# A change to a kernel

A Trainium2 kernel in raw Bass. Each change is traced through the code before it is run; then its result is given, and at the end why.

## The inputs

From the reference program:

~~~python
kernel_name = 'mk_xattn_ffn_d1_seqx_r8_af38a8'
~~~

The reference program's inputs, by name, type and shape:

~~~text
x: float32 [16, 256, 128]
ctx_1024: float32 [16, 1601, 128]
L0_xattn_q_w: float32 [128, 128]
L0_xattn_q_b: float32 [128]
L0_xattn_k_w: float32 [128, 128]
L0_xattn_k_b: float32 [128]
L0_xattn_v_w: float32 [128, 128]
L0_xattn_v_b: float32 [128]
L0_xattn_o_w: float32 [128, 128]
L0_xattn_o_b: float32 [128]
L0_ffn_router_w: float32 [8, 128]
L0_ffn_w1: float32 [8, 128, 512]
L0_ffn_w2: float32 [8, 512, 128]
~~~

## The kernel

This version passes the check below. Parts that the changes do not touch are left out, as marked.

~~~python
from contextlib import ExitStack
import numpy as np
import concourse.bass as bass
from concourse import mybir
F32 = mybir.dt.float32
F32R = mybir.dt.float32r
BF16 = mybir.dt.bfloat16
I32 = mybir.dt.int32
U32 = mybir.dt.uint32
ALU = mybir.AluOpType
ACT = mybir.ActivationFunctionType
AX = mybir.AxisListType.X
P = 128
BATCHES = 16
TOKENS = 256
CONTEXT = 1601
DIM = 128
HEADS = 16
HD = DIM // HEADS
BLOCK = 64
TILES = TOKENS // P
GROUPS = HEADS // 4
UNITS = GROUPS * TILES
EXPERTS = 8
HIDDEN = 512
ALL = BATCHES * TOKENS
CAPACITY = int(1.25 * ALL * 2 / EXPERTS) + 1
QUEUE = 1344
INIT_P = 64
INIT_R = QUEUE // INIT_P
USED = 1284
ROW = DIM + 2
EPS = 1e-5
MASKED = -1e30
FAR = float(1 << 20)
PARTS = 3
PAIRS = 6
FLAG_ROW = PAIRS * HD
MAX_ROWS = FLAG_ROW + 1
CONST_ROWS = P - FLAG_ROW
MASK_ROW = 64
KEY_TILE = [0, 0, 1, 2]
CHUNKS = [512, 512, USED - 1024]
FC = HIDDEN // P
IDENT, COSQ, SINQ, COSK, SINK = 0, P, P + TOKENS, P + 2 * TOKENS, P + 3 * TOKENS
EXPERT = P + 4 * TOKENS
LIMIT = EXPERT + 8
START = LIMIT + 8
TOK = START + 8
CONSTS = TOK + 2
WQ, WQR, WK, WKR, WV, WO, WR = (n * DIM for n in range(7))
WEIGHTS = WR + EXPERTS
def build(nc, x, ctx_in, weights, col_bias, row_bias, consts, consts16, q_rows, k_rows, w1, w2, out):
    scr_q = nc.dram_tensor("q_scratch", [2, MASK_ROW, HEADS * TOKENS], BF16).ap()
    scr_k = nc.dram_tensor("k_scratch", [2, FLAG_ROW, HEADS * TOKENS], BF16).ap()
    scr_m = nc.dram_tensor("maxima_scratch", [2, 2, 2, 16 * P], BF16).ap()
    queues = nc.dram_tensor("queues", [EXPERTS * QUEUE + 2 * ALL, ROW], F32).ap()
    es = ExitStack()
    with es:
        def sb(name, shape, dt=F32):
            return es.enter_context(nc.sbuf_tensor(name, shape, dt))
        def two(name, shape, dt=F32):
            return [sb(f"{name}{n}", shape, dt) for n in range(2)]
        def sem(name):
            return es.enter_context(nc.semaphore(name))
        bank = [es.enter_context(nc.psum_tensor(f"bank{n}", [P, 512], F32)) for n in range(8)]
# ... lines 67 to 70 left out
        rbias = sb("rbias", [P, DIM])
# ... lines 72 to 99 left out
        ctxT = sb("ctxT", [P, TOKENS])
        xres = two("xres", [P, TILES, DIM])
        x1 = two("x1", [P, TILES, DIM])
        stats2 = sb("stats2", [P, TILES, 6])
        mv2 = sb("mv2", [P, TILES, 2])
        var2 = sb("var2", [P, TILES])
        rstd2 = sb("rstd2", [P, TILES])
        rows = two("rows", [P, 2, TILES, ROW])
        base = two("base", [P, TILES, DIM])
        xn2T = sb("xn2T", [P, TOKENS])
# ... lines 110 to 119 left out
        picked = sb("picked", [P, 2, TILES, EXPERTS])
        index = two("index", [P, 2 * TILES], I32)
        mask_rows = sb("mask_rows", [P, 3, TOKENS], BF16)
        empty = sb("empty", [INIT_P, INIT_R, ROW])
# ... lines 124 to 136 left out
        with ExitStack() as packs:
            def pack_buffers(name, shape):
                return [packs.enter_context(nc.sbuf_tensor(f"{name}{n}", shape, BF16)) for n in range(2)]
# ... lines 140 to 143 left out
        S = {}
        for name in """consts_in masks_in pack_rows_in masks_made vbias_mm obias_s x_in c_in init_made spare_made init_out dump_out v_ones counted half_set
            stats1_s mv1_s var1_s rstd1_s xn1_s xt_mm xct_s q_mm k_mm roped_q roped_k qk_s part1 rest_s part2 part3
            scr_w packed0 packed1 packed2 packed3 a_mm max_s mparts mt_mm mt_s mscr_w m_packed0 m_packed1 v_mm v_s b_mm prob_s pv_mm csb_s
            ct_mm rec_s norm_s ctxt_mm ctxt_s y_mm xr_in xrb_s x1_s stats2_s mv2_s var2_s rstd2_s xn2_s
            rowcopy_s base_s tok_s base_out0 base_out1 xn2t_mm xn2t_s logit_mm top_s exp_gate gate_s both_s prefix_mm ranked
            router indexed past_dve past_pool past_sp scattered0 scattered1
            xs_in vacant_s tags_s w_in w_hi w_lo xt2_mm xt_hi xt_lo up_mm silu_s h_hi h_lo down_mm yt_s yt_mm ys_s added0 added1 added2""".split():
            S[name] = sem(name)
        block = es.enter_context(nc.Block())
        def after(eng, name, per, batch, n=None):
            n = per if n is None else n
            if isinstance(batch, int):
                if batch >= BATCHES:
                    batch, n = BATCHES - 1, per
                if batch * per + n <= 0:
                    return
            eng.wait_ge(S[name], batch * per + n)
        def after_same(eng, name, per, par, pair, ahead):
            n = pair + (par + ahead) // 2
            if not isinstance(n, int) or n >= 0:
                eng.wait_ge(S[f"{name}{(par + ahead) % 2}"], n * per + per)
        CONST_LOADS = 5 * 16
        PACK_ROWS = 6 * 16
        ROUTER = 11
        def apart(eng, name):
            eng.sem_inc(S[name], 1)
        def on(batch):
            return not isinstance(batch, int) or 0 <= batch < BATCHES
        FIRST, LOOP, END, LAST = -4, 2, 10, 18
        def steps(eng, body):
            for k in range(FIRST, LOOP):
                body(k, k % 2, k // 2)
            with eng.Fori(0, (END - LOOP) // 2) as n:
                body(n * 2 + LOOP, 0, n + LOOP // 2)
                body(n * 2 + (LOOP + 1), 1, n + LOOP // 2)
            for k in range(END, LAST):
                body(k, k % 2, k // 2)
        EX_LOOP, EX_END = 1, 7
        def experts(eng, body):
            body(0, 0)
            with eng.Fori(0, (EX_END - EX_LOOP) // 2) as n:
                body(n * 2 + EX_LOOP, 1)
                body(n * 2 + (EX_LOOP + 1), 0)
            body(7, 1)
        NCH = len(CHUNKS)
        def chunk_done(eng, name, per, e, c, n=None):
            n = per if n is None else n
            v = (e * NCH + c) * per + n
            if isinstance(e, int) and v <= 0:
                return
            eng.wait_ge(S[name], v)
        def added_all(eng, e):
            for c in range(NCH):
                eng.wait_ge(S[f"added{c}"], e * (16 * len(tiles_of(c))))
        def tiles_of(c):
            return [(4 * c + t, t * P, min(P, CHUNKS[c] - t * P)) for t in range(-(-CHUNKS[c] // P))]
        @block.sync
        def _(sp):
            def load_x(j, par):
                if not on(j):
                    return
                after(sp, "xn1_s", 2, j - 2)
                apart(sp, "past_sp")
                after(sp, "stats1_s", 2, j - 1)
                apart(sp, "past_sp")
                sp.dma_start(xin[par][:], x[j, :, :].rearrange("(t p) c -> p t c", p=P)).then_inc(S["x_in"], 16)
            def load_context(j, par):
                if not on(j):
                    return
                after(sp, "xt_mm", 1, j - 1)
                apart(sp, "past_sp")
                sp.dma_start(cin[par][:], ctx_in[j, 0:TOKENS, :].rearrange("(t p) c -> p t c", p=P)).then_inc(S["c_in"], 16)
# ... lines 217 to 220 left out
            sp.dma_start(cbias[:], col_bias).then_inc(S["consts_in"], 16)
            sp.dma_start(rbias[:], row_bias.unsqueeze(0).to_broadcast([P, DIM])).then_inc(S["consts_in"], 16)
            sp.dma_start(cst16[:], consts16).then_inc(S["consts_in"], 16)
            sp.dma_start(mask_rows[MASK_ROW:P, 0, :], q_rows[MASK_ROW - FLAG_ROW:, :]).then_inc(S["masks_in"], 16)
            sp.dma_start(mask_rows[MASK_ROW:P, 1:3, :], k_rows[MASK_ROW - FLAG_ROW:, :, :]).then_inc(S["masks_in"], 16)
            load_x(1, 1)
            for n in range(2):
                sp.dma_start(scr_q[n, FLAG_ROW:MASK_ROW, :].rearrange("r (h t) -> r h t", h=HEADS),
                             q_rows[0:MASK_ROW - FLAG_ROW, :].unsqueeze(1).to_broadcast(
                                 [MASK_ROW - FLAG_ROW, HEADS, TOKENS])).then_inc(S["pack_rows_in"], 16)
                for v in range(2):
                    sp.dma_start(k_pack[n][FLAG_ROW:MASK_ROW, v, :, :],
                                 k_rows[0:MASK_ROW - FLAG_ROW, v, :].unsqueeze(1).to_broadcast(
                                     [MASK_ROW - FLAG_ROW, HEADS, TOKENS])).then_inc(S["pack_rows_in"], 16)
            def empty_queues(first, last):
                for e in range(first, last):
                    sp.dma_start(queues[e * QUEUE:(e + 1) * QUEUE, :].rearrange("(p r) c -> p r c", p=INIT_P),
                                 empty[:]).then_inc(S["init_out"], 16)
            load_context(1, 1)
# ... lines 240 to 243 left out
            REST_OF_QUEUES = [(2, 4), (4, 6), (6, 7), (7, 8)]
            def parts_out(j, par, s):
# ... lines 246 to 248 left out
                if s == 0:
# ... lines 250 to 254 left out
                    for part, at, times in ((0, 0, 3), (1, 3, 2), (2, 5, 1)):
                        sp.dma_start(to[:, at:at + times, :],
                                     parts[:, part, 0, :].unsqueeze(1).to_broadcast([P, times, TOKENS])
                                     ).then_inc(S["scr_w"], 16)
                else:
                    for at, run in ((0, 3), (3, 2), (5, 1)):
                        sp.dma_start(to[:, at:at + run, :], parts[:, 0:run, 1, :]).then_inc(S["scr_w"], 16)
            def pack(j, par, quarter):
                if not on(j):
                    return
                if quarter == 0:
                    after(sp, "scr_w", 96, j)
                    apart(sp, "past_sp")
                after(sp, "b_mm", UNITS, j - 2, 2 * quarter + 2)
                apart(sp, "past_sp")
                hs = slice(4 * quarter, 4 * quarter + 4)
                cs = slice(4 * quarter * TOKENS, (4 * quarter + 4) * TOKENS)
                sp.dma_start(q_pack[par][0:MASK_ROW, hs, :].rearrange("p h t -> p (h t)"), scr_q[par, :, cs]
                             ).then_inc(S[f"packed{quarter}"], 16)
                sp.dma_start(k_pack[par][0:FLAG_ROW, :, hs, :].rearrange("p v h t -> p v (h t)"),
                             scr_k[par, :, cs].unsqueeze(1).to_broadcast([FLAG_ROW, 2, 4 * TOKENS])
                             ).then_inc(S[f"packed{quarter}"], 16)
            def maxima_out(j, par, half):
                if not on(j):
                    return
                after(sp, "mt_s", 2, j, half + 1)
                apart(sp, "past_sp")
                after(sp, f"m_packed{half}", 16, j - 2)
                sp.dma_start(scr_m[par, half].rearrange("s (r q) -> (s r) q", q=P), maxT[half][:]).then_inc(S["mscr_w"], 16)
            def maxima_in(j, par, half):
                if not on(j):
                    return
                after(sp, "mscr_w", 32, j, 16 * half + 16)
                sp.dma_start(q_pack[par][MAX_ROWS:MAX_ROWS + 2, 8 * half:8 * half + 8, :].rearrange("p h t -> p (h t)"),
                             scr_m[par, half]).then_inc(S[f"m_packed{half}"], 16)
            def body(k, par, pair):
                other = 1 - par
                if isinstance(k, int) and k == -2:
                    sp.wait_ge(S["pack_rows_in"], PACK_ROWS)
                pack(k + 1, other, 3)
                parts_out(k + 2, par, 0)
                parts_out(k + 2, par, 1)
                maxima_out(k, par, 1)
                maxima_in(k, par, 1)
                pack(k + 2, par, 0)
                if not (isinstance(k, int) and k == FIRST):
                    if not (isinstance(k, int) and k == FIRST + 1):
                        load_context(k + 4, par)
                    load_x(k + 5, other)
                maxima_out(k + 1, other, 0)
                pack(k + 2, par, 1)
                if on(k - 2):
                    after(sp, "base_s", 1, k - 2)
                    sp.dma_start(out[bass.ds((k - 2) * TOKENS, TOKENS), :].rearrange("(t p) c -> p t c", p=P),
                                 base[par][:]).then_inc(S[f"base_out{par}"], 16)
                maxima_in(k + 1, other, 0)
                if on(k):
                    after(sp, "x1_s", 1, k - 2)
                    apart(sp, "past_sp")
                    after(sp, "xrb_s", 1, k - 1)
                    apart(sp, "past_sp")
                    sp.dma_start(xres[par][:], x[k, :, :].rearrange("(t p) c -> p t c", p=P)).then_inc(S["xr_in"], 16)
                pack(k + 2, par, 2)
                if isinstance(k, int) and -2 <= k < LOOP:
                    empty_queues(*REST_OF_QUEUES[k + 2])
            steps(sp, body)
            def load_expert(e, par):
                if isinstance(e, int) and e >= EXPERTS:
                    return
                if not isinstance(e, int) or e >= 2:
                    sp.wait_ge(S["tags_s"], (e - 1) * 4)
                    apart(sp, "past_sp")
                chunk_done(sp, "xt2_mm", 1, e - 1, 0)
                apart(sp, "past_sp")
                start = e * QUEUE
                sp.dma_start(xs[par][:, 0:10, :],
                             queues[bass.ds(start, 10 * P), :].rearrange("(p t) c -> p t c", t=10)).then_inc(S["xs_in"], 16)
                sp.dma_start(xs[par][0:USED - 10 * P, 10, :],
                             queues[bass.ds(start + 10 * P, USED - 10 * P), :]).then_inc(S["xs_in"], 16)
            def load_weights(e, par):
                if isinstance(e, int) and e >= EXPERTS:
                    return
                if not isinstance(e, int) or e >= 2:
                    sp.wait_ge(S["w_lo"], (e - 1) * 2)
                    apart(sp, "past_sp")
                if not isinstance(e, int) or e >= 1:
                    sp.wait_ge(S["w_hi"], e * 2)
                    apart(sp, "past_sp")
                sp.dma_start(w1raw[par][:], w1[e, :, :]).then_inc(S["w_in"], 16)
                sp.dma_start(w2raw[par][:], w2[e, :, :].rearrange("(c f) h -> f c h", f=P)).then_inc(S["w_in"], 16)
            load_weights(0, 0)
            for n in range(2):
                sp.wait_ge(S[f"scattered{n}"], BATCHES // 2 * 2 * TILES * 16)
            load_expert(0, 0)
            def body2(e, par):
                load_weights(e + 1, 1 - par)
                load_expert(e + 1, 1 - par)
# ... lines 352 to 354 left out
            for n in range(2):
                sp.wait_ge(S[f"base_out{n}"], 16 * BATCHES // 2)
            added_all(sp, EXPERTS)
        @block.tensor
        def _(pe):
            def mm(o, l, r, start=True, stop=True):
                return nc.tensor.matmul(o, l, r, start=start, stop=stop)
            ab, bb, cb = bank[0:2], bank[2:4], bank[4]
            m0, m1, m2 = bank[5:8]
            def readers(k, *waits):
                for name, per, batch, n in (waits if isinstance(k, int) else waits[-1:]):
                    after(pe, name, per, batch, n)
            def in_turn(n, this, before):
                return before[n:] + this[:n]
            def m0_read(k, n):
                readers(k, *in_turn(n, [("v_s", 1, k + 1, 1), ("norm_s", 2, k - 1, 1), ("roped_q", 2, k + 3, 2),
                                        ("ranked", 1, k - 2, 1)],
                                    [("v_s", 1, k, 1), ("norm_s", 2, k - 2, 1), ("roped_q", 2, k + 2, 2),
                                     ("ranked", 1, k - 3, 1)]))
            def m1_read(k, n):
                readers(k, *in_turn(n, [("mt_s", 2, k, 2), ("xct_s", 1, k + 3, 1), ("norm_s", 2, k - 1, 2),
                                        ("mt_s", 2, k + 1, 1), ("ctxt_s", 1, k - 1, 1)],
                                    [("mt_s", 2, k - 1, 2), ("xct_s", 1, k + 2, 1), ("norm_s", 2, k - 2, 2),
                                     ("mt_s", 2, k, 1), ("ctxt_s", 1, k - 2, 1)]))
            def m2_read(k, n):
                readers(k, *in_turn(n, [("xn2t_s", 1, k - 2, 1), ("indexed", 2, k - 2, 2), ("roped_k", 2, k + 3, 2),
                                        ("x1_s", 1, k - 1, 1)],
                                    [("xn2t_s", 1, k - 3, 1), ("indexed", 2, k - 3, 2), ("roped_k", 2, k + 2, 2),
                                     ("x1_s", 1, k - 2, 1)]))
# ... lines 384 to 428 left out
            def values(k, par):
                j = k + 1
                if on(j):
                    m0_read(k, 0)
                    after(pe, "xct_s", 1, j)
                    for a in range(3):
                        last = mm(m0[:, a * P:(a + 1) * P], xcT[1 - par][:, TOKENS + BLOCK * a:TOKENS + BLOCK * a + P],
                                  wts[:, WV:WV + DIM])
                    last.then_inc(S["v_mm"], 1)
            def maxima_across(k, j, half, n):
                if on(j):
                    m1_read(k, n)
                    after(pe, "mparts", 4, j, 2 * half + 2)
                    nc.tensor.transpose(m1[0:32, 0:64].bitcast(BF16),
                                        max_parts[half][:].rearrange("p s h i -> p (s h i)"), ident16
                                        ).then_inc(S["mt_mm"], 1)
            def inputs_across(k, par):
                j = k + 3
                if on(j):
                    m1_read(k, 1)
                    after(pe, "xn1_s", 2, j)
                    after(pe, "c_in", 16, j)
                    for t in range(TILES):
                        nc.tensor.transpose(m1[:, t * P:(t + 1) * P], xn1[1 - par][:, t, :], ident)
                    for t in range(TILES):
                        last = nc.tensor.transpose(m1[:, (2 + t) * P:(3 + t) * P], cin[1 - par][:, t, :], ident)
                    last.then_inc(S["xt_mm"], 1)
            def project(k, par, m, w, wr, cols, name, free, n):
                if on(k + 3):
                    free(k, n)
                    after(pe, "xct_s", 1, k + 3)
                    mm(m[:, 0:TOKENS], wts[:, w:w + DIM], xcT[1 - par][:, cols:cols + TOKENS])
                    mm(m[:, TOKENS:2 * TOKENS], wts[:, wr:wr + DIM], xcT[1 - par][:, cols:cols + TOKENS]
                       ).then_inc(S[name], 1)
            def context_across(k, par, t):
                j = k - 1
                if on(j):
                    (m0_read if t == 0 else m1_read)(k, 1 + t)
                    after(pe, "csb_s", 2, j)
                    for g in range(GROUPS):
                        last = nc.tensor.transpose((m0, m1)[t][:, g * P:(g + 1) * P],
                                                   csb[1 - par][:, g, t * P:(t + 1) * P], ident)
                    last.then_inc(S["ct_mm"], 1)
            def body(k, par, pair):
                if isinstance(k, int) and k == -1:
                    pe.wait_ge(S["obias_s"], 1)
                for u in range(UNITS):
                    scores_by_key(k, par, u)
# ... lines 477 to 532 left out
            pe.wait_ge(S["consts_in"], CONST_LOADS)
            mm(cb[:, 0:DIM], cbias[:, 4:5].to_broadcast([P, P]), wts[:, WO:WO + DIM]).then_inc(S["vbias_mm"], 1)
            steps(pe, body)
            up, downs, xt, yt = bank[0:4], (bank[4], bank[7]), bank[5], bank[6]
            def rows_across(e, par, c):
                c0 = e * NCH + c
                if c == 0:
                    if isinstance(e, int) and e >= EXPERTS:
                        return
                    pe.wait_ge(S["xs_in"], e * 32 + 32)
                chunk_done(pe, "xt_hi", 1, e, c - 1)
                chunk_done(pe, "xt_lo", 1, e, c - 1)
                for t, col, n in tiles_of(c):
                    last = nc.tensor.transpose(xt[:, col:col + n], xs[par][0:n, t, 0:DIM], ident[0:n, 0:n])
                last.then_inc(S["xt2_mm"], 1)
            def hidden(e, par, c, sp_):
                n = CHUNKS[c]
                chunk_done(pe, "xt_lo", 1, e, c)
                if c == 0:
                    pe.wait_ge(S["w_lo"], 2 * e + 2)
                for f in range(FC):
                    chunk_done(pe, "h_hi", FC, e, c - 1, f + 1)
                    for i, (a, b) in enumerate(((0, 0), (1, 0), (0, 1))):
                        last = mm(up[f][:, 0:n], w1p[par][:, a, f * P:(f + 1) * P], xTp[sp_][:, b, 0:n], i == 0, i == 2)
                    last.then_inc(S["up_mm"], 1)
            def out_of_hidden(e, par, c, sp_):
                n = CHUNKS[c]
                down = downs[sp_]
                chunk_done(pe, "yt_s", 1, e, c - 2)
                for f in range(FC):
                    chunk_done(pe, "h_lo", FC, e, c, f + 1)
                    for i, (a, b) in enumerate(((0, 0), (1, 0), (0, 1))):
                        last = mm(down[:, 0:n], w2p[par][:, a, f, :], hidp[sp_][:, b, f, 0:n],
                                  f == 0 and i == 0, f == FC - 1 and i == 2)
                last.then_inc(S["down_mm"], 1)
            def results_across(e, c, sp_):
                chunk_done(pe, "yt_s", 1, e, c)
                chunk_done(pe, "ys_s", 1, e, c - 1)
                for t, col, n in tiles_of(c):
                    last = nc.tensor.transpose(yt[0:n, (col // P) * DIM:(col // P + 1) * DIM], yT[sp_][:, col:col + n], ident)
                last.then_inc(S["yt_mm"], 1)
# ... lines 574 to 590 left out
            def e_par(par):
                return par * NCH
# ... lines 593 to 600 left out
        def _(act):
            bb, cb = bank[2:4], bank[4]
            m0, m1, m2 = bank[5:8]
            def exponentials(k, par, u):
                if not on(k):
                    return
                after(act, "b_mm", UNITS, k, u + 1)
                after(act, "pv_mm", UNITS, k, u - 1)
                nc.scalar.activation(probs[u % 2][:], bb[u % 2][:], ACT.Exp).then_inc(S["prob_s"], 1)
            def copy_sums(j, par, p):
                if not on(j):
                    return
                after(act, "pv_mm", UNITS, j, 4 * p + 4)
                after(act, "ct_mm", 2, j - 2)
                nc.scalar.copy(csb[par][:, 2 * p:2 * p + 2, :].rearrange("p g t -> p (g t)"), cb[:]).then_inc(S["csb_s"], 1)
            def copy_maxima(j, half):
                if not on(j):
                    return
                after(act, "mt_mm", 2, j, half + 1)
                after(act, "mscr_w", 32, j - 1, 16 * half + 16)
                nc.scalar.copy(maxT[half][:], m1[0:32, 0:64].bitcast(BF16)).then_inc(S["mt_s"], 1)
            def body(k, par, pair):
                copy_maxima(k, 1)
                exponentials(k, par, 0)
                if isinstance(k, int) and k == -1:
                    act.wait_ge(S["v_ones"], 4)
                if on(k + 1):
                    after(act, "v_mm", 1, k + 1)
                    after(act, "pv_mm", UNITS, k - 1)
                    nc.scalar.copy(v_sb[1 - par][:, :, :, 0:HD],
                                   m0[:, 0:3 * P].rearrange("p (a h c) -> p a h c", a=3, c=HD)).then_inc(S["v_s"], 1)
                copy_sums(k - 1, 1 - par, 1)
                exponentials(k, par, 1)
                if on(k + 3):
                    after(act, "xt_mm", 1, k + 3)
                    after(act, "v_mm", 1, k + 1)
                    nc.scalar.copy(xcT[1 - par][:], m1[:]).then_inc(S["xct_s"], 1)
                exponentials(k, par, 2)
                if on(k - 2):
                    after(act, "xn2t_mm", 1, k - 2)
                    after(act, "logit_mm", 1, k - 3)
                    nc.scalar.copy(xn2T[:], m2[:, 0:TOKENS]).then_inc(S["xn2t_s"], 1)
                if on(k - 2):
                    after(act, "xn2_s", 2, k - 2)
                    nc.scalar.copy(rows[par][:, 1, :, 0:DIM], rows[par][:, 0, :, 0:DIM]).then_inc(S["rowcopy_s"], 1)
                exponentials(k, par, 3)
                copy_maxima(k + 1, 0)
                exponentials(k, par, 4)
                copy_sums(k, par, 0)
                if on(k - 2):
                    after(act, "top_s", 1, k - 2)
                    nc.scalar.activation(ediff[:], diff[:], ACT.Exp).then_inc(S["exp_gate"], 1)
                exponentials(k, par, 5)
                if on(k - 1):
                    after(act, "ctxt_mm", 1, k - 1)
                    after(act, "y_mm", 1, k - 2)
                    nc.scalar.copy(ctxT[:], m1[:, 0:TOKENS]).then_inc(S["ctxt_s"], 1)
                exponentials(k, par, 6)
                if on(k + 3):
                    after(act, "qk_s", 1, k + 3)
                    after(act, "scr_w", 96, k + 2)
                    nc.scalar.copy(parts[:, 0, :, :], qk[:]).then_inc(S["part1"], 1)
                exponentials(k, par, 7)
                if on(k + 3):
                    after(act, "rest_s", 1, k + 3)
                    nc.scalar.copy(parts[:, 1, :, :], rest[:]).then_inc(S["part2"], 1)
            steps(act, body)
            up, downs, xt = bank[0:4], (bank[4], bank[7]), bank[5]
            def split_rows(e, c, s):
                if isinstance(e, int) and e >= EXPERTS:
                    return
                chunk_done(act, "xt2_mm", 1, e, c)
                chunk_done(act, "up_mm", FC, e, c - 2)
                nc.scalar.copy(xTp[s][:, 0, 0:CHUNKS[c]], xt[:, 0:CHUNKS[c]]).then_inc(S["xt_hi"], 1)
            def split_weights(e, par):
                if isinstance(e, int) and e >= EXPERTS:
                    return
                act.wait_ge(S["w_in"], 32 * e + 32)
                chunk_done(act, "down_mm", 1, e - 2, NCH - 1)
                nc.scalar.copy(w1p[par][:, 0, :], w1raw[par][:]).then_inc(S["w_hi"], 1)
                nc.scalar.copy(w2p[par][:, 0, :, :], w2raw[par][:]).then_inc(S["w_hi"], 1)
            def copy_results(e, c, s):
                chunk_done(act, "down_mm", 1, e, c)
                chunk_done(act, "yt_mm", 1, e, c - 2)
                nc.scalar.copy(yT[s][:, 0:CHUNKS[c]], downs[s][:, 0:CHUNKS[c]]).then_inc(S["yt_s"], 1)
# ... lines 686 to 714 left out
        def _(dve):
# ... lines 716 to 718 left out
            def maximum(j, par, u):
                if not on(j):
                    return
                hg, i2 = divmod(u, TILES)
                after(dve, "a_mm", UNITS, j, u + 1)
                if u == 0:
                    after(dve, "mparts", 4, j - 2)
                v.reduce_max(maxima[par][:, 4 * hg:4 * hg + 4, i2],
                             ab[u % 2][:].rearrange("p (h c) -> p h c", c=P), AX).then_inc(S["max_s"], 1)
            def maximum_parts(j, par, half, n):
                if not on(j):
                    return
                src = maxima[par][:, 8 * half:8 * half + 8, :]
                if n == 0:
                    after(dve, "max_s", UNITS, j, 4 * half + 4)
                    after(dve, "mt_mm", 2, j - 1, half + 1)
                    v.tensor_scalar(max_parts[half][:, 0, :, :], src, -1.0, None, ALU.mult).then_inc(S["mparts"], 1)
                else:
                    after(dve, "mparts", 4, j, 2 * half + 1)
                    v.scalar_tensor_tensor(max_parts[half][:, 1, :, :], src, -1.0, max_parts[half][:, 0, :, :],
                                           ALU.mult, ALU.subtract).then_inc(S["mparts"], 1)
            def norm1(k, par, n):
# ... lines 741 to 755 left out
                elif n == 2:
                    after(dve, "mv1_s", 2, j)
                    after(dve, "rstd1_s", 1, j - 1)
                    v.tensor_scalar(var1[:], mv1[:, :, 1], EPS, None, ALU.add).then_inc(S["var1_s"], 1)
                else:
                    after(dve, "rstd1_s", 1, j)
# ... lines 762 to 765 left out
            def norm2(k, par, n):
# ... lines 767 to 781 left out
                else:
                    after(dve, "mv2_s", 2, j)
                    after(dve, "rstd2_s", 1, j - 1)
                    v.tensor_scalar(var2[:], mv2[:, :, 1], EPS, None, ALU.add).then_inc(S["var2_s"], 1)
            def normalise_result(k, par, pair, t):
                j = k - 2
                if not on(j):
                    return
                if t == 0:
                    after(dve, "rstd2_s", 1, j)
                    after_same(dve, "scattered", 64, par, pair, -4)
                    after_same(dve, "base_out", 16, par, pair, -4)
                v.tensor_scalar(rows[par][:, 0, t, 0:DIM], x1[par][:, t, :], mv2[:, t, 0:1], rstd2[:, t:t + 1],
                                ALU.subtract, ALU.mult).then_inc(S["xn2_s"], 1)
# ... lines 796 to 811 left out
            def rope(k, name, mms, m, which, c0, b0, i):
                if not on(k + 3):
                    return
                if i == 0:
                    after(dve, mms, 1, k + 3)
                    after(dve, "qk_s", 1, k + 2)
                v.scalar_tensor_tensor((straight, turned)[i][:, which, :], m[:, i * TOKENS:(i + 1) * TOKENS],
                                       cbias[:, b0 + i:b0 + i + 1], cst[:, c0 + i * TOKENS:c0 + (i + 1) * TOKENS],
                                       ALU.add, ALU.mult).then_inc(S[name], 1)
            def route(k, par, n):
                j = k - 2
                if not on(j):
                    return
                def done(ins):
                    ins.then_inc(S["router"], 1)
                def need(count):
                    after(dve, "router", ROUTER, j, count)
# ... lines 829 to 848 left out
                elif n == 3:
                    need(3)
                    after(dve, "prefix_mm", 1, j - 1)
                    v.tensor_tensor(both16[:], chosen[:, 0, :, :], chosen[:, 1, :, :], ALU.add).then_inc(S["both_s"], 1)
                elif n == 4:
                    after(dve, "prefix_mm", 1, j)
# ... lines 855 to 861 left out
                    done(v.tensor_tensor(over[:], place[:], cst[:, LIMIT:LIMIT + 8].unsqueeze(1).to_broadcast(
                        [P, TILES, EXPERTS]), ALU.is_ge))
                    v.tensor_tensor(count[:], count[:], m0[:, 16:24], ALU.add).then_inc(S["ranked"], 1)
                elif n == 5:
                    need(6)
# ... lines 867 to 869 left out
                elif n == 6:
# ... lines 871 to 873 left out
                    need(8)
                    v.tensor_copy(rows[par][:, 0, :, DIM], gate[:, 1, :]).then_inc(S["gate_s"], 1)
                    v.tensor_tensor(rows[par][:, 1, :, DIM], gate[:, 1, :], ediff[:], ALU.mult).then_inc(S["gate_s"], 1)
                else:
                    need(9)
                    with nc.allow_low_precision(reason="places are whole numbers below 2**24"):
                        done(v.reduce_sum(sums[:], picked[:].rearrange("p s t e -> p (s t) e"), AX))
                        need(10)
                        v.tensor_tensor(index[par][:], sums[:], nowhere[:], ALU.min).then_inc(S["gate_s"], 1)
                    after(dve, "gate_s", 3, j)
                    done(v.tensor_scalar(nowhere[:], nowhere[:], float(2 * TOKENS), None, ALU.add))
            def masks(n):
                if n == 0:
                    dve.wait_ge(S["masks_in"], 32)
                for dst, src in ((q_pack[n], 0), (k_pack[n][:, 0], 1), (k_pack[n][:, 1], 2)):
                    v.tensor_copy(dst[MASK_ROW:P], mask_rows[MASK_ROW:P, src, :].unsqueeze(1).to_broadcast(
                        [P - MASK_ROW, HEADS, TOKENS])).then_inc(S["masks_made"], 1)
            def start():
                dve.wait_ge(S["vbias_mm"], 1)
                v.tensor_tensor(rbias[:], rbias[:], cb[:, 0:DIM], ALU.add).then_inc(S["obias_s"], 1)
            def body(k, par, pair):
                other = 1 - par
                maximum(k + 1, other, 1)
                norm1(k, par, 0)
                normalise_result(k, par, pair, 0)
                normalise_result(k, par, pair, 1)
                maximum(k + 1, other, 2)
                norm1(k, par, 1)
                maximum(k + 1, other, 3)
                context(k)
                maximum_parts(k + 1, other, 0, 0)
                norm1(k, par, 2)
                maximum_parts(k + 1, other, 0, 1)
                route(k, par, 0)
                maximum(k + 1, other, 4)
                route(k, par, 1)
                rope(k, "roped_q", "q_mm", m0, 0, COSQ, 0, 0)
                route(k, par, 2)
                rope(k, "roped_q", "q_mm", m0, 0, COSQ, 0, 1)
                route(k, par, 3)
                maximum(k + 1, other, 5)
                norm1(k, par, 3)
                if isinstance(k, int) and k == FIRST:
                    start()
                rope(k, "roped_k", "k_mm", m2, 1, COSK, 2, 0)
                rope(k, "roped_k", "k_mm", m2, 1, COSK, 2, 1)
                if isinstance(k, int) and -3 <= k < -1:
                    masks(k + 3)
                maximum(k + 1, other, 6)
                route(k, par, 4)
                route(k, par, 5)
                route(k, par, 6)
                maximum(k + 1, other, 7)
                route(k, par, 7)
                maximum_parts(k + 1, other, 1, 0)
                if on(k - 1):
                    after(dve, "y_mm", 1, k - 1)
                    after(dve, "xrb_s", 1, k - 1)
                    after(dve, "base_s", 1, k - 3)
                    v.tensor_tensor(x1[other][:].rearrange("p t c -> p (t c)"),
                                    xres[other][:].rearrange("p t c -> p (t c)"), m2[:, 0:TOKENS], ALU.add
                                    ).then_inc(S["x1_s"], 1)
                maximum_parts(k + 1, other, 1, 1)
                norm2(k, par, 0)
                maximum(k + 2, par, 0)
                norm2(k, par, 1)
                norm2(k, par, 2)
            steps(dve, body)
            xt, yt = bank[5], bank[6]
            def rest_of_rows(e, c, s):
                if isinstance(e, int) and e >= EXPERTS:
                    return
                chunk_done(dve, "xt_hi", 1, e, c)
                v.tensor_tensor(xTp[s][:, 1, 0:CHUNKS[c]], xt[:, 0:CHUNKS[c]], xTp[s][:, 0, 0:CHUNKS[c]].bitcast(F32),
                                ALU.subtract).then_inc(S["xt_lo"], 1)
            def rest_of_weights(e, par):
                if isinstance(e, int) and e >= EXPERTS:
                    return
                dve.wait_ge(S["w_hi"], 2 * e + 2)
                v.tensor_tensor(w1p[par][:, 1, :], w1raw[par][:], w1p[par][:, 0, :].bitcast(F32), ALU.subtract
                                ).then_inc(S["w_lo"], 1)
                v.tensor_tensor(w2p[par][:, 1, :, :], w2raw[par][:], w2p[par][:, 0, :, :].bitcast(F32), ALU.subtract
                                ).then_inc(S["w_lo"], 1)
            def weigh_results(e, par, c, s):
                chunk_done(dve, "yt_mm", 1, e, c)
                if isinstance(e, int) or c == 0:
                    dve.wait_ge(S["tags_s"], 4 * e + 4)
                back, since = (c - 2) % NCH, e if c >= 2 else e - 1
                if not isinstance(e, int) or since >= 0:
                    each = 16 * len(tiles_of(back))
                    dve.wait_ge(S[f"added{back}"], since * each + each)
# ... lines 965 to 967 left out
                ins = v.tensor_tensor(ys[s][:, 0:m, :], yt[:, 0:m * DIM].rearrange("p (t c) -> p t c", c=DIM),
                                      row_gate[par][:, t0:t0 + m].unsqueeze(2).to_broadcast([P, m, DIM]), ALU.mult)
                for t, col, n in part:
                    i = col // P
                    ins = v.tensor_tensor(ys[s][0:n, i, :], yt[0:n, i * DIM:(i + 1) * DIM],
                                          row_gate[par][0:n, t:t + 1].to_broadcast([n, DIM]), ALU.mult)
                ins.then_inc(S["ys_s"], 1)
            rest_of_weights(0, 0)
            rest_of_rows(0, 0, 0)
            def body2(e, par):
                first = isinstance(e, int) and e == 0
                for c in range(NCH):
                    s = (par * NCH + c) % 2
# ... lines 981 to 987 left out
                        chunk_done(dve, "h_hi", FC, e, c, f + 1)
                        v.tensor_tensor(hidp[s][:, 1, f, 0:CHUNKS[c]], hid[s][:, f, 0:CHUNKS[c]],
                                        hidp[s][:, 0, f, 0:CHUNKS[c]].bitcast(F32), ALU.subtract
                                        ).then_inc(S["h_lo"], 1)
                    if c >= 2:
                        weigh_results(e, par, c - 2, s)
                    elif not first:
                        weigh_results(e - 1, 1 - par, c + 1, s)
                    if c == 0:
                        rest_of_weights(e + 1, 1 - par)
            experts(dve, body2)
            e = EXPERTS - 1
            s = (NCH * EXPERTS - 1) % 2
            weigh_results(e, e % 2, NCH - 2, 1 - s)
            weigh_results(e, e % 2, NCH - 1, s)
        @block.gpsimd
        def _(pool):
            g = nc.gpsimd
            g.memset(half_neg[:], -0.5).then_inc(S["half_set"], 1)
            g.memset(empty[:], 0.0).then_inc(S["init_made"], 1)
            g.iota(spare_i[:], pattern=[[1, 11]], base=ALL + 1, channel_multiplier=10).then_inc(S["spare_made"], 1)
            pool.wait_ge(S["spare_made"], 1)
            g.tensor_copy(spare[:], spare_i[:]).then_inc(S["spare_made"], 1)
            pool.wait_ge(S["half_set"], 1)
            def rows_out(k, par):
                j = k - 2
                if not on(j):
                    return
                pool.wait_ge(S["init_out"], 16 * EXPERTS)
                after(pool, "gate_s", 3, j)
                after(pool, "rowcopy_s", 1, j)
                after(pool, "tok_s", 2, j)
                apart(pool, "past_pool")
                for n in range(2 * TILES):
                    g.indirect_dma_start(queues, bass.IndirectOffsetOnAxis(ap=index[par][:, n:n + 1], axis=0),
                                         rows[par][:, n // TILES, n % TILES, :], None, compute_op=ALU.add
                                         ).then_inc(S[f"scattered{par}"], 16)
            def start():
                for n in range(2):
                    g.memset(v_sb[n][:], 0.0).then_inc(S["v_ones"], 1)
                pool.wait_ge(S["v_ones"], 2)
                for n in range(2):
                    g.memset(v_sb[n][:, :, :, HD:2 * HD], 1.0).then_inc(S["v_ones"], 1)
                pool.wait_ge(S["consts_in"], CONST_LOADS)
                g.tensor_copy(count[:], cst[:, START:START + 8]).then_inc(S["counted"], 1)
                for choice in range(2):
                    g.tensor_scalar(nowhere[:, choice * TILES:(choice + 1) * TILES], cst[:, TOK:TOK + TILES], 2.0,
                                    float(EXPERTS * QUEUE + choice), ALU.mult, ALU.add).then_inc(S["counted"], 1)
                g.tensor_scalar(tok[:], cst[:, TOK:TOK + 2], 1.0, None, ALU.add).then_inc(S["half_set"], 1)
                pool.wait_ge(S["half_set"], 2)
            def body(k, par, pair):
                if on(k - 2):
                    j = k - 2
                    after(pool, "xn2_s", 2, j)
                    apart(pool, "past_pool")
                    g.tensor_tensor(base[par][:], x1[par][:], rows[par][:, 0, :, 0:DIM], ALU.add).then_inc(S["base_s"], 1)
                    after(pool, "tok_s", 2, j - 1)
                    apart(pool, "past_pool")
                    g.tensor_copy(rows[par][:, :, :, DIM + 1],
                                  tok[:].unsqueeze(1).to_broadcast([P, 2, TILES])).then_inc(S["tok_s"], 1)
                    after(pool, "tok_s", 2, j, 1)
                    apart(pool, "past_pool")
                    g.tensor_scalar(tok[:], tok[:], float(TOKENS), None, ALU.add).then_inc(S["tok_s"], 1)
                if on(k + 4):
                    after(pool, "var1_s", 1, k + 4)
                    after(pool, "xn1_s", 2, k + 3)
                    g.tensor_tensor(rstd1[:], var1[:], half_neg[:], ALU.pow).then_inc(S["rstd1_s"], 1)
                if on(k - 1):
                    after(pool, "xr_in", 16, k - 1)
                    pool.wait_ge(S["obias_s"], 1)
                    g.tensor_tensor(xres[1 - par][:], xres[1 - par][:],
                                    rbias[:].unsqueeze(1).to_broadcast([P, TILES, DIM]), ALU.add
                                    ).then_inc(S["xrb_s"], 1)
                if isinstance(k, int) and k == FIRST:
                    start()
                if on(k + 3):
                    after(pool, "roped_q", 2, k + 3)
                    after(pool, "roped_k", 2, k + 3)
                    after(pool, "part1", 1, k + 2)
                    after(pool, "rest_s", 1, k + 2)
                    g.tensor_tensor(qk[:], straight[:], turned[:], ALU.add).then_inc(S["qk_s"], 1)
                    after(pool, "part1", 1, k + 3)
                    after(pool, "part2", 1, k + 2)
                    g.tensor_tensor(rest[:], qk[:], parts[:, 0, :, :], ALU.subtract).then_inc(S["rest_s"], 1)
                if on(k + 3):
                    after(pool, "part2", 1, k + 3)
                    g.tensor_tensor(parts[:, 2, :, :], rest[:], parts[:, 1, :, :], ALU.subtract).then_inc(S["part3"], 1)
                if on(k - 1):
                    after(pool, "var2_s", 1, k - 1)
                    after(pool, "xn2_s", 2, k - 2)
                    g.tensor_tensor(rstd2[:], var2[:], half_neg[:], ALU.pow).then_inc(S["rstd2_s"], 1)
                rows_out(k, par)
            steps(pool, body)
            for n in range(2):
                pool.wait_ge(S[f"base_out{n}"], 16 * BATCHES // 2)
            pool.wait_ge(S["dump_out"], 16)
            def body2(e, par):
                pool.wait_ge(S["xs_in"], e * 32 + 32)
                if not isinstance(e, int) or e > 0:
                    added_all(pool, e - 1)
                apart(pool, "past_pool")
                for n, a, b in ((P, 0, 10), (USED - 10 * P, 10, 11)):
                    g.tensor_copy(row_gate[par][0:n, a:b], xs[par][0:n, a:b, DIM]).then_inc(S["tags_s"], 1)
                    pool.wait_ge(S["spare_made"], 2)
                    g.tensor_scalar(vacant[0:n, a:b], xs[par][0:n, a:b, DIM + 1], 0.0, None, ALU.is_equal
                                    ).then_inc(S["vacant_s"], 1)
                    pool.wait_ge(S["vacant_s"], e * 6 + 3 * (a // 10) + 1)
                    apart(pool, "past_pool")
                    g.tensor_tensor(vacant[0:n, a:b], vacant[0:n, a:b], spare[0:n, a:b], ALU.mult).then_inc(S["vacant_s"], 1)
                    pool.wait_ge(S["vacant_s"], e * 6 + 3 * (a // 10) + 2)
                    apart(pool, "past_pool")
                    g.tensor_tensor(vacant[0:n, a:b], vacant[0:n, a:b], xs[par][0:n, a:b, DIM + 1], ALU.add
                                    ).then_inc(S["vacant_s"], 1)
                    pool.wait_ge(S["vacant_s"], e * 6 + 3 * (a // 10) + 3)
                    apart(pool, "past_pool")
                    g.tensor_scalar(row_token[par][0:n, a:b], vacant[0:n, a:b], -1.0, None, ALU.add).then_inc(S["tags_s"], 1)
                for c in range(NCH):
                    s = (par * NCH + c) % 2
                    chunk_done(pool, "ys_s", 1, e, c)
                    if c == 0:
                        pool.wait_ge(S["tags_s"], 4 * e + 4)
                    if c == 0 and (not isinstance(e, int) or e > 0):
                        added_all(pool, e)
                    apart(pool, "past_pool")
                    for t, col, n in tiles_of(c):
                        g.indirect_dma_start(out, bass.IndirectOffsetOnAxis(
                            ap=row_token[par][0:n, t:t + 1], axis=0),
                            ys[s][0:n, col // P, :], None, compute_op=ALU.add).then_inc(S[f"added{c}"], 16)
            experts(pool, body2)
            added_all(pool, EXPERTS)
def shape_constants():
# ... lines 1119 to 1122 left out
    freqs = (f(1.0) / f(10000.0) ** (np.arange(half, dtype=f) / f(half))).astype(f)
    ang = np.arange(TOKENS, dtype=f)[None, :] * freqs[(np.arange(P) // HEADS) % half][:, None]
    cos, sin = np.cos(ang).astype(f), np.sin(ang).astype(f)
    sin = np.where((np.arange(P) // HEADS < half)[:, None], -sin, sin)
    scale = f(HD ** -0.5)
    c[:, COSQ:COSQ + TOKENS], c[:, SINQ:SINQ + TOKENS] = cos * scale, sin * scale
# ... lines 1129 to 1132 left out
    c[:, START:START + 8] = e * QUEUE
    c[:, TOK:TOK + 2] = np.arange(P)[:, None] + np.arange(TILES) * P
    c16 = np.zeros((P, 3 * P), f)
    c16[:, 0:P] = np.eye(P)
# ... lines 1137 to 1140 left out
    q[0] = t < BLOCK
    q[MASK_ROW - FLAG_ROW:] = (t % BLOCK)[None, :] == np.arange(BLOCK)[:, None]
    k = np.zeros((CONST_ROWS, 2, TOKENS), f)
    k[0] = np.where(t // BLOCK == 1, MASKED, 0)
    k[1:3] = 1
    j, r = np.arange(BLOCK)[:, None], (t % BLOCK)[None, :]
    for odd in range(2):
        under = (t // BLOCK % 2 == odd)[None, :]
        k[MASK_ROW - FLAG_ROW:, odd] = np.where(np.where(under, r <= j, r >= j), 0, MASKED)
    b = mybir.dt.np(BF16)
    return c, c16.astype(b), q.astype(b), k.astype(b)
def kernel(x, ctx_1024, L0_xattn_q_w, L0_xattn_q_b, L0_xattn_k_w, L0_xattn_k_b, L0_xattn_v_w, L0_xattn_v_b,
# ... lines 1153 to 1155 left out
    def by_dim(w, turn):
        a = np.asarray(w).reshape((HEADS, HD) + np.asarray(w).shape[1:])
        if turn:
            a = np.concatenate([a[:, HD // 2:], a[:, :HD // 2]], axis=1)
        a = np.swapaxes(a, 0, 1)
        return a.reshape((DIM,) + a.shape[2:])
# ... lines 1162 to 1174 left out
    ins = [nc.dram_tensor(n, a.shape, mybir.dt.from_np(a.dtype), kind="ExternalInput").ap() for n, a in arrays.items()]
    out = nc.dram_tensor("out", [ALL + QUEUE, DIM], F32, kind="ExternalOutput").ap()
# ... lines 1177 to 1180 left out
~~~

## The check

Each version is built for the chip and then run in the instruction-level simulator with its race detector on. The run must end, and the outputs must be finite and agree with the reference within bounds. A version can fail by a data race, a semaphore race, a deadlock, NaN or inf, wrong values, a read of memory that it has not written, or a refusal by the build. The simulator fills memory that was never written with NaN and refuses most reads of bytes that still belong to an earlier tile.

## Change 1, to the kernel above

~~~diff
--- before.py
+++ after.py
@@ -171,6 +171,7 @@
         def on(batch):
             return not isinstance(batch, int) or 0 <= batch < BATCHES
         FIRST, LOOP, END, LAST = -4, 2, 10, 18
+        DRAIN = BATCHES - 3
         def steps(eng, body):
             for k in range(FIRST, LOOP):
                 body(k, k % 2, k // 2)
@@ -1009,8 +1010,7 @@
             pool.wait_ge(S["spare_made"], 1)
             g.tensor_copy(spare[:], spare_i[:]).then_inc(S["spare_made"], 1)
             pool.wait_ge(S["half_set"], 1)
-            def rows_out(k, par):
-                j = k - 2
+            def rows_ready(j, par):
                 if not on(j):
                     return
                 pool.wait_ge(S["init_out"], 16 * EXPERTS)
@@ -1018,10 +1018,12 @@
                 after(pool, "rowcopy_s", 1, j)
                 after(pool, "tok_s", 2, j)
                 apart(pool, "past_pool")
-                for n in range(2 * TILES):
-                    g.indirect_dma_start(queues, bass.IndirectOffsetOnAxis(ap=index[par][:, n:n + 1], axis=0),
-                                         rows[par][:, n // TILES, n % TILES, :], None, compute_op=ALU.add
-                                         ).then_inc(S[f"scattered{par}"], 16)
+            def row_out(j, par, n):
+                if not on(j):
+                    return
+                g.indirect_dma_start(queues, bass.IndirectOffsetOnAxis(ap=index[par][:, n:n + 1], axis=0),
+                                     rows[par][:, n // TILES, n % TILES, :], None, compute_op=ALU.add
+                                     ).then_inc(S[f"scattered{par}"], 16)
             def start():
                 for n in range(2):
                     g.memset(v_sb[n][:], 0.0).then_inc(S["v_ones"], 1)
@@ -1036,6 +1038,17 @@
                 g.tensor_scalar(tok[:], cst[:, TOK:TOK + 2], 1.0, None, ALU.add).then_inc(S["half_set"], 1)
                 pool.wait_ge(S["half_set"], 2)
             def body(k, par, pair):
+                other = 1 - par
+                late = not isinstance(k, int) or k <= DRAIN
+                if on(k - 1):
+                    after(pool, "xr_in", 16, k - 1)
+                    pool.wait_ge(S["obias_s"], 1)
+                    g.tensor_tensor(xres[other][:], xres[other][:],
+                                    rbias[:].unsqueeze(1).to_broadcast([P, TILES, DIM]), ALU.add
+                                    ).then_inc(S["xrb_s"], 1)
+                if late:
+                    rows_ready(k - 3, other)
+                    row_out(k - 3, other, 0)
                 if on(k - 2):
                     j = k - 2
                     after(pool, "xn2_s", 2, j)
@@ -1052,12 +1065,8 @@
                     after(pool, "var1_s", 1, k + 4)
                     after(pool, "xn1_s", 2, k + 3)
                     g.tensor_tensor(rstd1[:], var1[:], half_neg[:], ALU.pow).then_inc(S["rstd1_s"], 1)
-                if on(k - 1):
-                    after(pool, "xr_in", 16, k - 1)
-                    pool.wait_ge(S["obias_s"], 1)
-                    g.tensor_tensor(xres[1 - par][:], xres[1 - par][:],
-                                    rbias[:].unsqueeze(1).to_broadcast([P, TILES, DIM]), ALU.add
-                                    ).then_inc(S["xrb_s"], 1)
+                if late:
+                    row_out(k - 3, other, 1)
                 if isinstance(k, int) and k == FIRST:
                     start()
                 if on(k + 3):
@@ -1066,9 +1075,14 @@
                     after(pool, "part1", 1, k + 2)
                     after(pool, "rest_s", 1, k + 2)
                     g.tensor_tensor(qk[:], straight[:], turned[:], ALU.add).then_inc(S["qk_s"], 1)
+                if late:
+                    row_out(k - 3, other, 2)
+                if on(k + 3):
                     after(pool, "part1", 1, k + 3)
                     after(pool, "part2", 1, k + 2)
                     g.tensor_tensor(rest[:], qk[:], parts[:, 0, :, :], ALU.subtract).then_inc(S["rest_s"], 1)
+                if late:
+                    row_out(k - 3, other, 3)
                 if on(k + 3):
                     after(pool, "part2", 1, k + 3)
                     g.tensor_tensor(parts[:, 2, :, :], rest[:], parts[:, 1, :, :], ALU.subtract).then_inc(S["part3"], 1)
@@ -1076,7 +1090,10 @@
                     after(pool, "var2_s", 1, k - 1)
                     after(pool, "xn2_s", 2, k - 2)
                     g.tensor_tensor(rstd2[:], var2[:], half_neg[:], ALU.pow).then_inc(S["rstd2_s"], 1)
-                rows_out(k, par)
+                if isinstance(k, int) and k >= DRAIN:
+                    rows_ready(k - 2, par)
+                    for n in range(2 * TILES):
+                        row_out(k - 2, par, n)
             steps(pool, body)
             for n in range(2):
                 pool.wait_ge(S[f"base_out{n}"], 16 * BATCHES // 2)
~~~

### Trace

1. The diff, in order.
 - Hunk 1 adds `DRAIN = BATCHES - 3` = 13.
 - Hunk 2 turns `rows_out(k, par)` into `rows_ready(j, par)`: waits on `init_out`, `gate_s`, `rowcopy_s` and `tok_s`, then a `past_pool` increment.
 - Hunk 3 adds `row_out(j, par, n)`: one accumulating scatter of `rows[par]` through `index[par]` into `queues`, incrementing `scattered{par}`.
 - Hunk 4 sets `other` and `late`, moves the `xres` bias add (`xrb_s`) to the head of the Pool body, then calls `rows_ready(k - 3, other)` and `row_out(k - 3, other, 0)`.
 - Hunk 5 removes the old bias add and places scatter 1.
 - Hunks 6 and 7 place scatters 2 and 3 around the `rest` subtraction.
 - Hunk 8 replaces the final `rows_out(k, par)` by a drain for int `k >= DRAIN`.

2. `DRAIN` and batch coverage at the end. For int k from 10 to 13, `late` is true and batches 7, 8, 9, 10 go out. For k = 13 to 17 the drain sends 11, 12, 13, 14, 15. At k = 13, par = 1 and `other` = 0, so batch 10 uses buffer 0 and batch 11 uses buffer 1. Nothing is doubled or dropped at this end.

3. The moved bias add. At body k it waits for `xr_in` at 16k, the load of batch k-1. SP issues that load in its own body k-1, after `x1_s` of batch k-3 and `xrb_s` of batch k-2. DVE makes the first in its body k-2, and Pool makes the second at the head of body k-1. Earlier in that SP body stands the wait for `base_s` of batch k-3, which Pool raises in body k-1. None of these printed SP waits needs Pool body k. The operands stay in SBUF, and `obias_s` is raised by `start()` at k = -4. No cycle appears there.

4. Could a later scatter let a buffer be overwritten? DVE at body k rewrites `rows[par]` after `after_same(dve, "scattered", 64, par, pair, -4)`. For k = 6 this is pair 3, n = 1, value 128, so batches 0 and 2 are complete. Batch 2 now goes out in Pool body 5 instead of the end of body 4. Its last scatter follows the `rest` subtraction, which needs `roped_q` and `roped_k` of batch 8 from DVE body 5, before the DVE body 6 wait. ACT's row copy and Pool's tag copy both wait for `xn2_s`, which follows that DVE wait. `index[par]` is written later on the same DVE path. In the steady state the reuse is held back.

5. Steady readiness. At k = 6, batch 3 needs `gate_s` 12, `rowcopy_s` 4 and `tok_s` 8. All are raised by work of stage 5, and `tok_s` 8 comes from Pool body 5. Later Pool `tok` work changes `tok`, not the already copied column of `rows[1]`. The base operation of body 6 reads `rows[0]`, while the scatter reads `rows[1]`.

6. The first trips. `steps` runs int k = -4 to 1. At those, k-3 runs from -7 to -2, `on` is false, and nothing is scattered. Next comes `with eng.Fori(0, (END - LOOP) // 2) as n` with `body(n * 2 + LOOP, 0, ...)`. The trip n = 0 is k = 2, so k-3 = -1. Is batch -1 suppressed? `on(batch)` returns `not isinstance(batch, int) or 0 <= batch < BATCHES`. Here k is a loop expression and not an int, so `on(k - 3)` is true. `late` is true for the same reason. The old scatter had j = k-2 = 0 at this trip, which is a real batch.

7. Do the waits stop it? With batch = -1, `gate_s` needs -1·3+3 = 0, `rowcopy_s` needs -1+1 = 0, and `tok_s` needs -2+2 = 0. All pass at once. `init_out` needs 128: SP issues two queue fills in body -2, two in -1, one in 0 and one in 1. Queues 0 and 1 belong to code left out in part, but the old code met the same count for batch 0. The wait is satisfiable and holds back nothing that concerns `index`.

8. What does the issued instruction read? par = 0, so `other` = 1, and `row_out(-1, 1, 0)` takes its offsets from `index[1][:, 0:1]` and its data from `rows[1][:, 0, 0, :]`. The writer of `index[par]` is `route(k, par, 7)`, with j = k-2. Int k = -4 to 1 gives j < 0, so static bodies write nothing. k = 2 writes `index[0]`, and `index[1]` is first written at k = 3, for batch 1. The data columns of `rows[1]` are likewise first written by `normalise_result` at k = 3, and its tag column by Pool body 3.

9. Could DVE reach k = 3 before this scatter? `normalise_result` of batch 1 needs `rstd2_s` of batch 1, which Pool produces near the end of body k = 2, after all four of these scatters are issued. So `index[1]` is certainly unwritten when Pool comes to scatter 0. The declaration `index = two("index", [P, 2 * TILES], I32)` gives it no initial contents, and no printed line sets them. Offsets from fill bytes would also point outside the table of rows.

10. Further consequences. The false batch adds 64 to `scattered1`, so its total is 576 against SP's final wait of 512. Each DVE wait on it is satisfied one batch too early, so reuse of `rows[1]` and `index[1]` could race with an unfinished scatter. The trip k = 3 handles batch 0 in buffer 0 correctly. These faults come after the first read.

11. Weighing. The end of the schedule, the moved addition and the steady reuse hold. The trip k = 2 scatters batch -1 on every schedule, because the guard is open for loop expressions and all its batch waits equal 0. The read of unwritten `index[1]` and `rows[1]` is certain and comes before the possible race from the surplus count. The forecast is a read of memory that was never written, or the out-of-bounds row it yields.

Verdict before the run: it reads memory that it has not written, or goes out of bounds (chance of passing: 3 in 100).

### Result

The version read memory that it had not written, or went out of bounds.

~~~text
RuntimeError: Attempt to read data for sbuf tensor index1 (id: 74) accessed memory that's uninitialized
~~~

## Trying a fix

Steps 6 to 8 found it: at loop trip k = 2, `row_out(k - 3, other, 0)` handles batch -1 and takes its offsets from `index[1]`, the `index1` of the message. Pool must pass k = 2 with an integer, so that `on` is false; step 10's surplus 64 then also disappears.

~~~diff
--- before.py
+++ after.py
@@ -173,10 +173,10 @@
         FIRST, LOOP, END, LAST = -4, 2, 10, 18
         DRAIN = BATCHES - 3
-        def steps(eng, body):
-            for k in range(FIRST, LOOP):
+        def steps(eng, body, loop=LOOP):
+            for k in range(FIRST, loop):
                 body(k, k % 2, k // 2)
-            with eng.Fori(0, (END - LOOP) // 2) as n:
-                body(n * 2 + LOOP, 0, n + LOOP // 2)
-                body(n * 2 + (LOOP + 1), 1, n + LOOP // 2)
+            with eng.Fori(0, (END - loop) // 2) as n:
+                body(n * 2 + loop, 0, n + loop // 2)
+                body(n * 2 + (loop + 1), 1, n + loop // 2)
             for k in range(END, LAST):
                 body(k, k % 2, k // 2)
@@ -1095,5 +1095,5 @@
                     for n in range(2 * TILES):
                         row_out(k - 2, par, n)
-            steps(pool, body)
+            steps(pool, body, LOOP + 2)
             for n in range(2):
                 pool.wait_ge(S[f"base_out{n}"], 16 * BATCHES // 2)
~~~

Pool now unrolls k = 2 and 3 and loops over 4 to 9. Batch -1 is dropped, batch 0 goes out at k = 3 and batch 1 at k = 4, so each scatter semaphore totals 512. Other engines keep their loops, including SP's `REST_OF_QUEUES` indexing. The risk is a semaphore race hidden by the first read, since `rowcopy_s` and `gate_s` are now waited for one body later; DVE waits on `gate_s` itself, and ACT raises `rowcopy_s` in queue order. Chance of passing: 85 in 100.

The patched version passed the check.

The run confirms that the fault is gone and that no race shows behind it, the risk that the forecast named; the patched version was not run on a chip. The patch cures the fault: Pool's trip k = 2 now carries the integer -1 into `on`, and no wait is added. It keeps the delayed, spread scatters and gives up only two looped Pool bodies, which become static.

## Why change 1 failed

The deciding rule comes from the code: `on` filters integers only, so every trip of `eng.Fori`, the first included, must give a real batch to each call that `on` guards. Before the change `rows_out` used k-2, which is 0 on that trip; that offset protected the lines. The fault is in the program itself and would be there on a chip too (not run): whatever bytes `index[1]` held would steer four accumulating scatters.

The trace in hindsight. The forecast was right. Step 6 decided it by running the first `Fori` trip; steps 7 to 9 followed batch -1 to the unwritten buffer. Recounted: 64 per batch gives 512 for eight odd batches, 576 with the false one; the drain sends 11 to 15. Step 1 miscounts the hunks: the diff has seven, hunk 6 places both scatters 2 and 3, and hunk 7 holds the drain; this slip does not touch the forecast. The result does not settle step 9's out-of-range offsets or step 10's early reuse, neither of which was run.

To carry over. When a change moves work to another pipeline stage and the guard is skipped for loop expressions, compute the batch number on the first and the last dynamic trip and check that both are real batches; a wait whose value comes to 0 will not hold a false one back.
